# Down projection of the half tiles: transposed product in the free part of the YS bank, fp16 hi/lo split, and a product with the identity to turn it back

A Trainium2 kernel in raw Bass, reviewed for correctness before it was run.

## The reference

~~~python
import numpy as np
import jax
import jax.numpy as jnp
def _softmax(x, axis=-1):
    return jax.nn.softmax(x, axis=axis)
def _gelu(x):
    return jax.nn.gelu(x, approximate=True)
def _silu(x):
    return jax.nn.silu(x)
def _sigmoid(x):
    return jax.nn.sigmoid(x)
def _layernorm(x, axis=-1, eps=1e-05):
    m = jnp.mean(x, axis=axis, keepdims=True)
    v = jnp.var(x, axis=axis, keepdims=True)
    return (x - m) / jnp.sqrt(v + eps)
def _scatter_add(tgt, idx, src, axis=0):
    return tgt.at[idx].add(src)
def _segment_sum(src, seg, n):
    return jax.ops.segment_sum(src, seg, n)
kernel_name = 'mk_seq_preln_d1_jaxref_r4_f75eec'
def setup_inputs(seed: int=0):
    np.random.seed(seed)
    _w = jnp.asarray
    def _L0_attn_setup():
        import jax, jax.numpy as jnp
        import numpy as np
        D_IN = 256
        D_OUT = 256
        key = jax.random.key(seed)
        kx, kq, kk, kv = jax.random.split(key, 4)
        x = jax.random.normal(kx, (4, 512, D_IN), dtype=jnp.float32)
        s = 1.0 / np.sqrt(D_IN)
        Wq = jax.random.uniform(kq, (D_IN, D_OUT), jnp.float32, -s, s)
        Wk = jax.random.uniform(kk, (D_IN, D_OUT), jnp.float32, -s, s)
        Wv = jax.random.uniform(kv, (D_IN, D_OUT), jnp.float32, -s, s)
        return {'x': x, 'Wq': Wq, 'Wk': Wk, 'Wv': Wv}
    _L0_attn_in = _L0_attn_setup()
    def _L0_ffn_setup():
        import jax, jax.numpy as jnp
        import numpy as np
        B, S, H = (2, 512, 256)
        E_ROUTED = 8
        TOP_K = 2
        I = 512
        key = jax.random.key(seed)
        ks = jax.random.split(key, 9)
        s = 0.02
        return {'x': jax.random.normal(ks[0], (B, S, H), dtype=jnp.float32), 'shared_gate': jax.random.normal(ks[1], (I, H), dtype=jnp.float32) * s, 'shared_up': jax.random.normal(ks[2], (I, H), dtype=jnp.float32) * s, 'shared_down': jax.random.normal(ks[3], (H, I), dtype=jnp.float32) * s, 'gate_w': jax.random.normal(ks[4], (E_ROUTED, H, I), dtype=jnp.float32) * s, 'up_w': jax.random.normal(ks[5], (E_ROUTED, H, I), dtype=jnp.float32) * s, 'down_w': jax.random.normal(ks[6], (E_ROUTED, I, H), dtype=jnp.float32) * s, 'router_w': jax.random.normal(ks[7], (E_ROUTED, H), dtype=jnp.float32) * s, 'routing_bias': jnp.zeros((E_ROUTED,), dtype=jnp.float32)}
    _L0_ffn_in = _L0_ffn_setup()
    _d = {'L0_attn_x': _L0_attn_in['x'], 'L0_attn_Wq': _L0_attn_in['Wq'], 'L0_attn_Wk': _L0_attn_in['Wk'], 'L0_attn_Wv': _L0_attn_in['Wv'], 'L0_ffn_shared_gate': _L0_ffn_in['shared_gate'], 'L0_ffn_shared_up': _L0_ffn_in['shared_up'], 'L0_ffn_shared_down': _L0_ffn_in['shared_down'], 'L0_ffn_gate_w': _L0_ffn_in['gate_w'], 'L0_ffn_up_w': _L0_ffn_in['up_w'], 'L0_ffn_down_w': _L0_ffn_in['down_w'], 'L0_ffn_router_w': _L0_ffn_in['router_w'], 'L0_ffn_routing_bias': _L0_ffn_in['routing_bias']}
    _x0 = _d['L0_attn_x']
    _d['L0_attn_x'] = jax.random.normal(jax.random.fold_in(jax.random.key(seed), 1), (8, 512, 256), dtype=_x0.dtype)
    del _x0
    return _d
def reference(L0_attn_x, L0_attn_Wq, L0_attn_Wk, L0_attn_Wv, L0_ffn_shared_gate, L0_ffn_shared_up, L0_ffn_shared_down, L0_ffn_gate_w, L0_ffn_up_w, L0_ffn_down_w, L0_ffn_router_w, L0_ffn_routing_bias):
    def _L0_attn_ref(x, Wq, Wk, Wv):
        import jax, jax.numpy as jnp
        import numpy as np
        D_IN = 256
        D_OUT = 256
        n = x.shape[1]
        q = jnp.einsum('bnd,de->bne', x, Wq)
        k = jnp.einsum('bnd,de->bne', x, Wk)
        v = jnp.einsum('bnd,de->bne', x, Wv)
        scores = jnp.einsum('bqe,bke->bqk', q, k)
        causal = jnp.tril(jnp.ones((n, n), dtype=bool))
        scores = jnp.where(causal, scores, -jnp.inf)
        attn = jax.nn.softmax(scores / jnp.sqrt(jnp.float32(k.shape[-1])), axis=-1)
        return jnp.einsum('bqk,bke->bqe', attn, v)
    def _L0_ffn_ref(x, shared_gate, shared_up, shared_down, gate_w, up_w, down_w, router_w, routing_bias):
        import jax, jax.numpy as jnp
        import numpy as np
        B, S, H = (2, 512, 256)
        E_ROUTED = 8
        TOP_K = 2
        I = 512
        b, s, h = x.shape
        shared = jnp.einsum('bsi,hi->bsh', jax.nn.silu(jnp.einsum('bsh,ih->bsi', x, shared_gate)) * jnp.einsum('bsh,ih->bsi', x, shared_up), shared_down)
        logits = jnp.einsum('bsh,eh->bse', x, router_w) + routing_bias
        probs = jax.nn.sigmoid(logits)
        scores, indices = jax.lax.top_k(probs, TOP_K)
        scores = scores / jnp.sum(scores, axis=-1, keepdims=True)
        t = b * s
        xf = x.reshape(t, h)
        idx = indices.reshape(t, TOP_K)
        sc = scores.reshape(t, TOP_K)
        w = jnp.zeros((t, E_ROUTED), dtype=x.dtype)
        w = w.at[jnp.arange(t)[:, None], idx].add(sc)
        g = jax.nn.silu(jnp.einsum('th,ehi->tei', xf, gate_w))
        u = jnp.einsum('th,ehi->tei', xf, up_w)
        combined = jnp.einsum('tei,eih,te->th', g * u, down_w, w)
        return shared + combined.reshape(b, s, h)
    x = L0_attn_x
    x = x + _L0_attn_ref(_layernorm(x, axis=-1), L0_attn_Wq, L0_attn_Wk, L0_attn_Wv)
    x = x + _L0_ffn_ref(_layernorm(x, axis=-1), L0_ffn_shared_gate, L0_ffn_shared_up, L0_ffn_shared_down, L0_ffn_gate_w, L0_ffn_up_w, L0_ffn_down_w, L0_ffn_router_w, L0_ffn_routing_bias)
    return x
_drawn_inputs = setup_inputs
def setup_inputs(seed=0):
    import zlib
    import numpy as np
    out = dict(_drawn_inputs(seed))
    spreads = {'L0_ffn_routing_bias': (0.0, 0.8)}
    factors = {'L0_ffn_gate_w': 3.398,
     'L0_ffn_up_w': 3.355,
     'L0_ffn_down_w': 3.355,
     'L0_ffn_router_w': 3.923,
     'L0_ffn_shared_gate': 2.858,
     'L0_ffn_shared_up': 2.692,
     'L0_ffn_shared_down': 2.703}
    for name, (base, spread) in spreads.items():
        noise = np.random.default_rng([zlib.crc32(name.encode()), seed]).standard_normal(out[name].shape)
        drawn = base * np.exp(spread * noise) if base else spread * noise
        out[name] = jnp.asarray(drawn.astype(out[name].dtype))
    for name, factor in factors.items():
        out[name] = (out[name] * factor).astype(out[name].dtype)
    return out
~~~

## The kernel before

This version passed the check below.

Parts that the change does not touch are left out, as marked.

~~~python
from contextlib import ExitStack
import concourse.bass as bass
from concourse import mybir
F32 = mybir.dt.float32
F16 = mybir.dt.float16
U8 = mybir.dt.uint8
BF16 = mybir.dt.bfloat16
I32 = mybir.dt.int32
ALU = mybir.AluOpType
ACT = mybir.ActivationFunctionType
X = mybir.AxisListType.X
ds = bass.ds
P = 128
B, S, D = 8, 512, 256
T = B * S
E, TOPK, I = 8, 2, 512
NB = S // P
KD = D // P
KI = I // P
NP = NB * (NB + 1) // 2
TT = 256
HP = P // 2
UNITS = (TOPK * T - E) // HP + E
PAIRS = (TOPK * T // HP - 3 * E) // 4
HALVES = E - 1
QUADS = (TOPK * T // HP - 7 * E) // 8
MORE = PAIRS - 2 * QUADS
EARLY = 2 * (QUADS - 1)
SINGLES = (UNITS - 4 * PAIRS - HALVES) // 2
TAB = PAIRS + SINGLES + HALVES
EPS = 1e-5
WS = 16.0
NEG = -1e30
FAR = float(1 << 20)
MAT = KD * I
WJ = 3 * MAT
CH = WJ // 4
CHUNKS = 4
REG = T + P
SPARE = E * REG
ROWS = (E + 1) * REG
RW = 2 * D + 2 * (1 + E)
RC = RW // 2
SHARED = T // TT
GROUPS = PAIRS // 2
FILL = 3
SILU = SHARED - 2
FIRST_ADDS = (("pair", 0), ("single", 0), ("single", 1), ("pair", 1), ("single", 2), ("single", 3), ("single", 4),
              ("pair", 2))
FIRST_SINGLES, FIRST_HALF = 6, 2
# ... lines 51 to 60 left out
ALL_ADDS, ADDED = added()
# ... lines 62 to 71 left out
def wait(eng, sem, value):
    if isinstance(value, int) and value <= 0:
        return
    eng.wait_ge(sem, value)
def gate(eng, sem, value, passed):
    if isinstance(value, int) and value <= 0:
        return
# ... lines 79 to 90 left out
def build(nc, x, wq_t, wk_t, wv, w_all, router, bias, out):
    with ExitStack() as ctx:
        ctx.enter_context(nc.allow_low_precision(reason="sums of whole numbers below 2^24, written as int32"))
        def sb(name, width, dt):
            return ctx.enter_context(nc.sbuf_tensor(name, [P, width], dt))
        def sem(name):
            return ctx.enter_context(nc.semaphore(name))
        rows = nc.dram_tensor("rows", [ROWS, RC], I32, kind="Internal").ap()
# ... lines 99 to 157 left out
        spare = w[:, E * 2 * WJ:(E + 1) * 2 * WJ]
        xn2t_odd = spare[:, 0:2 * KD * S]
        xn32b = spare[:, 2048:4096].bitcast(F32)
        stats1 = spare[:, 4096:4096 + 2 * NB * 6].bitcast(F32)
        phl1 = spare[:, 5632:6144]
        ident32 = spare[:, 4144:4144 + 2 * P].bitcast(F32)
        h_odd = p32[:, :].bitcast(F16)
        xt = xn2t
        xs_t = ptr
        th_s = xn32
        h_s = xnrow
        ht = v
        ysb = (p32, phl[:, :].bitcast(F32))
        aux = wm[:, 0:16 * (1 + E)].bitcast(I32)
        aux_s = wm[:, 16 * (1 + E):24 * (1 + E)].bitcast(I32)
        ysb_s = tt[:, :].bitcast(F32)
        tabs = phl[:, :].bitcast(F32)
        tio, oh, ot = (tabs[:, i * PAIRS * E:(i + 1) * PAIRS * E] for i in range(3))
        tf = tabs[:, 3 * PAIRS * E:3 * PAIRS * E + 16 * E]
        ti = tabs[:, 3 * PAIRS * E + 16 * E:3 * PAIRS * E + 21 * E].bitcast(I32)
        tsum = tabs[:, 3 * PAIRS * E + 21 * E:3 * PAIRS * E + 21 * E + 2 * PAIRS]
        xh = x1[:, 0:4 * P].bitcast(F16)
        aux_h = x1[:, 4 * P:4 * P + 2 * (1 + E)].bitcast(I32)
        yh = x1[:, 8 * P:8 * P + 2 * D]
        th_h = th_s[:, 512:768]
        h_h = h_s[:, 1024:1536]
        bank = [ctx.enter_context(nc.psum_tensor(f"bank{i}", [P, 512], F32)) for i in range(8)]
        G, U, Y = [bank[0], bank[2]], [bank[1], bank[3]], bank[4]
        PT0, PT1, PT2 = bank[5], bank[6], bank[7]
        GS, US, YS = bank[6], bank[7], bank[5]
        T_BANK, V_BANK, S_BANK, PV_BANK = (PT0, PT1), (U[0], U[1]), (G[1], PT0, PT1, PT2), (G[0], PT2)
        c_rdy = sem("c_rdy")
        c_dve = sem("c_dve")
        c_pad = sem("c_pad")
        small_in = sem("small_in")
        x_in = [sem(f"x_in{b}") for b in range(B)]
        qk_in = sem("qk_in")
        wv_in = sem("wv_in")
        prep_mm = sem("prep_mm")
        wv_hi, rw_hi, wm_hi = sem("wv_hi"), sem("rw_hi"), sem("wm_hi")
        wv_lo, rw_lo, wm_lo, bias_rdy = sem("wv_lo"), sem("rw_lo"), sem("wm_lo"), sem("bias_rdy")
        w_in = [sem("w_in0"), sem("w_in1")]
        w_scaled, w_hi = sem("w_scaled"), sem("w_hi")
        w_lo = sem("w_lo")
        dump_in = sem("dump_in")
        ln1, ln2 = sem("ln1"), sem("ln2")
        shift1, shift2 = sem("shift1"), sem("shift2")
        rstd1_rdy, rstd2_rdy = sem("rstd1_rdy"), sem("rstd2_rdy")
        xn_put = sem("xn_put")
# ... lines 207 to 226 left out
        r_exp, r_dve = sem("r_exp"), sem("r_dve")
        px_mm, px_dve = sem("px_mm"), sem("px_dve")
        sidx_rdy = sem("sidx_rdy")
        rows_zero = sem("rows_zero")
        rows_in = [sem("rows_in0"), sem("rows_in1")]
        cnt_mm = sem("cnt_mm")
        tab, tab2, tab3 = sem("tab"), sem("tab2"), sem("tab3")
        tio_rdy = sem("tio_rdy")
        gu_mm = sem("gu_mm")
        f_tanh, f_sg, f_h, f_hi, f_lo = sem("f_tanh"), sem("f_sg"), sem("f_h"), sem("f_hi"), sem("f_lo")
        dn_mm = sem("dn_mm")
        y_read, y_first = sem("y_read"), sem("y_first")
        xt_in = [sem("xt_in0"), sem("xt_in1")]
        xs_in = [sem("xs_in0"), sem("xs_in1")]
        ax_in = [sem(f"ax_in{i}") for i in range(4)]
        as_in = [sem(f"as_in{i}") for i in range(4)]
        gs_mm, ds_mm = sem("gs_mm"), sem("ds_mm")
        fs_tanh, fs_h, fs_hi, fs_lo = (sem(f"fs_{n}") for n in ("tanh", "h", "hi", "lo"))
        hs_in = sem("hs_in")
        ys_read = sem("ys_read")
        xh_in = [sem("xh_in0"), sem("xh_in1")]
        ah_in = [sem("ah_in0"), sem("ah_in1")]
        gh_mm, dh_mm, yh_read = sem("gh_mm"), sem("dh_mm"), sem("yh_read")
        fh_tanh, fh_h, fh_hi, fh_lo = (sem(f"fh_{n}") for n in ("tanh", "h", "hi", "lo"))
        y_out = sem("y_out")
        out_done = sem("out_done")
        sp_past, pool_past, dve_past, act_past = (sem(f"{n}_past") for n in ("sp", "pool", "dve", "act"))
        R_STEPS = 13
        LN_STEPS = 6
        T_STEPS, T2_STEPS, T3_STEPS = 20, 28, 26
        ROWS_PER = TOPK * NB * 16
        R_MASK = 7
        AW = 2 * (1 + E)
        def at(q):
            return q * (q + 1) // 2
        def p_parts(q):
            if q == 1:
                return phl1, 0
            return phl, (0, None, 2 * P, 8 * P)[q]
        def p_part(q, lo):
            t, o = p_parts(q)
            n = (q + 1) * P
            return t[:, o + lo * n:o + (lo + 1) * n]
        def scattered(b):
            return ROWS_PER * (b // 2 + 1)
        def xn2t_of(b):
            return xnt if b == B - 1 else (xn2t, xn2t_odd)[b % 2]
        def xnt_of(b):
            return xn2t_odd if b == 1 else xnt
        XN_BANK = (PT1, PT2)
# ... lines 277 to 291 left out
        PARTS = (Y, GS)
        LAST_CHUNKS = ((G[1], U[1]), (US, YS))
        def blk(t3):
            return t3.rearrange("p (n d) -> p n d", n=NB)
        def w_ap(j, part, off, n):
            at_ = part * WJ + off
            if isinstance(j, int):
                return w[:, j * (2 * WJ) + at_:j * (2 * WJ) + at_ + n]
            return w[:, :].bitcast(U8)[:, ds(j * (4 * WJ) + 2 * at_, 2 * n)].bitcast(F16)
        PASSES = ((0, 0), (0, 1), (1, 0))
        block = ctx.enter_context(nc.Block())
        @block.sync
        def _(sp):
# ... lines 305 to 314 left out
            def xn_transpose(b):
                if b >= B:
                    return
                if b != 1:
                    wait(sp, s_mm, NB * (1 if b == 2 else b))
                sp.wait_ge(xn_lo, b)
                sp.dma_start_transpose(xnt_of(b)[:, :].rearrange("p (n r) -> p n r", r=P),
# ... lines 322 to 340 left out
            def out_base(b):
# ... lines 342 to 344 left out
                sp.dma_start(out[ds(b * S, S), :].rearrange("(n p) d -> p n d", p=P),
                             blk(x1[:, ds(b * (NB * D), NB * D)])).then_inc(out_done, 16)
            x_load(0)
            sp.dma_start(v[:, 0:1024].bitcast(F32).rearrange("p (k d) -> p k d", k=KD),
# ... lines 349 to 433 left out
            def load_pair_rows(row, ring, read):
                slot = ring % 2
                free_rows(read)
                sp.dma_start_transpose(
                    xt[:, slot * 4 * TT:(slot + 1) * 4 * TT].rearrange("p (c r) -> p c r", r=TT),
                    rows[ds(row, TT), 0:D].bitcast(F16)).then_inc(xt_in[slot], 16)
            def load_pair_aux(row, ring, seen, used):
                gate(sp, ax_in[ring], seen, sp_past)
# ... lines 442 to 445 left out
            def load_single_rows(row, slot, read):
                gate(sp, gs_mm, read, sp_past)
                sp.dma_start_transpose(
                    xs_t[:, slot * 4 * P:(slot + 1) * 4 * P].rearrange("p (c r) -> p c r", r=P),
                    rows[ds(row, P), 0:D].bitcast(F16)).then_inc(xs_in[slot], 16)
            def load_single_aux(row, slot, seen, used):
                gate(sp, as_in[slot], seen, sp_past)
# ... lines 453 to 457 left out
            def load_half_rows(m):
# ... lines 459 to 461 left out
                sp.dma_start_transpose(
                    xh[:, m % 2 * 4 * P:(m % 2 + 1) * 4 * P].rearrange("p (c r) -> p c r", r=P),
                    rows[ds(half_row(m), P), 0:D].bitcast(F16)).then_inc(xh_in[m % 2], 16)
            def load_half_aux(m):
                if m >= HALVES:
# ... lines 467 to 469 left out
                sp.dma_start(aux_h[0:HP, m % 2 * (1 + E):(m % 2 + 1) * (1 + E)],
                             rows[ds(half_row(m), HP), D:RC]).then_inc(ah_in[m % 2], 16)
            def hs_transpose(k, slot):
                gate(sp, ds_mm, k - 1, sp_past)
                gate(sp, fs_lo, k + 1, sp_past)
                sp.dma_start_transpose(
                    ht[:, slot * 8 * P:(slot + 1) * 8 * P].rearrange("p (c r) -> p c r", r=P),
                    h_s[:, 0:4 * TT]).then_inc(hs_in, 16)
            def first_groups():
                load_single_rows(single_row(2), 0, 1)
# ... lines 480 to 501 left out
                sp.wait_ge(tab3, T3_STEPS)
                sp.wait_ge(out_done, 16 * B)
                load_half_rows(0)
            def group(i):
                par = i % 2
                if i + 3 < SINGLES:
# ... lines 508 to 541 left out
        def _(pool):
# ... lines 543 to 603 left out
            def w_low(g):
                j, c = divmod(g, CHUNKS)
                pool.wait_ge(w_hi, g + 1)
                cc.tensor_tensor(w_ap(j, 1, c * CH, CH), wst[:, (g % 2) * CH:(g % 2 + 1) * CH],
                                 w_ap(j, 0, c * CH, CH), ALU.subtract).then_inc(w_lo, 1)
            def put_idx(b):
                if b < 0:
# ... lines 611 to 617 left out
            def scatter(b, first, last):
# ... lines 619 to 624 left out
                for m in range(first, last):
                    n = m % NB
                    cc.indirect_dma_start(
                        rows, bass.IndirectOffsetOnAxis(ap=sidx_of(b)[:, m:m + 1], axis=0),
                        xrow[b % 2][:, n * RW:(n + 1) * RW].bitcast(I32), None).then_inc(rows_in[b % 2], 16)
            def zero_rows():
                pool.wait_ge(c_dve, 1)
# ... lines 632 to 720 left out
            w_low(35)
            def add_rows(index, part):
                cc.indirect_dma_start(out, bass.IndirectOffsetOnAxis(ap=index, axis=0), part, None,
                                      compute_op=ALU.add).then_inc(y_out, 16)
# ... lines 725 to 739 left out
            def y_add_half(m):
# ... lines 741 to 744 left out
                add_rows(aux_h[0:HP, col:col + 1], yh[0:HP, m % 2 * D:(m % 2 + 1) * D])
            def group(i):
                y_add(2 * i - 1)
                if 0 <= i - FIRST_HALF - 1 < HALVES:
# ... lines 749 to 760 left out
            def first_groups():
# ... lines 762 to 768 left out
                y_add(2)
            pool.wait_ge(out_done, 16 * B)
            pool.wait_ge(dump_in, 16)
            first_groups()
# ... lines 773 to 778 left out
        def _(act):
            a = nc.scalar
            def copy(o, i, scale=1.0):
                return a.activation(o, i, ACT.Copy, scale=scale)
            def w_scale(g):
                piece = wst[:, (g % 2) * CH:(g % 2 + 1) * CH]
                act.wait_ge(w_in[g % 2], 16 * (g // 2 + 1))
                copy(piece, piece, WS).then_inc(w_scaled, 1)
            def w_high(g):
                j, c = divmod(g, CHUNKS)
                act.wait_ge(w_scaled, g + 1)
                if g == E * CHUNKS:
# ... lines 791 to 793 left out
                    act.wait_ge(ln1, B * LN_STEPS)
                copy(w_ap(j, 0, c * CH, CH), wst[:, (g % 2) * CH:(g % 2 + 1) * CH]).then_inc(w_hi, 1)
            def xn_normalise(b):
                if b >= B:
# ... lines 798 to 806 left out
            def xn_high(b):
# ... lines 808 to 810 left out
                wait(act, xnt_in, 16 * b - 16)
                copy(xnrow[:, :].rearrange("p (n c) -> p n c", n=NB)[:, :, 0:D], blk(xn32[:, :])).then_inc(xn_hi, 1)
            def gate_fn(t):
                return (ACT.Silu, 0.0, 1.0 / WS) if by_silu(t) else (ACT.Tanh, 0.0, 0.5 / WS)
# ... lines 815 to 820 left out
            def split_h(t, half):
# ... lines 822 to 825 left out
                if shared and t == 1:
                    act.wait_ge(dump_in, 16)
                wait(act, dn_mm, t * 2 - (4 if shared else 2) + half + 1)
                copy((h_of_tile(t) if shared else h)[:, half * 512:(half + 1) * 512],
                     th[:, half * 512:(half + 1) * 512]).then_inc(f_hi, 1)
            def ffn_half(t, half):
                tanh(t, half)
                split_h(t, half)
            def t_high(b, m):
# ... lines 835 to 839 left out
                wait(act, s_mm, b * NB)
                copy(tt[:, m * S:(m + 1) * S], T_BANK[m][:, :]).then_inc(t_hi, 1)
            def v_high(b, m):
                if b >= B:
                    return
                act.wait_ge(v_mm, 2 * b + m + 1)
                wait(act, pv_mm, 2 * b)
                copy(v[:, m * S:(m + 1) * S], V_BANK[m][:, :]).then_inc(v_hi, 1)
            def exp_of(b, q):
                n = (q + 1) * P
# ... lines 850 to 855 left out
            def p_high(b, q):
                act.wait_ge(s_exp, NB * b + q + 1)
                wait(act, pt_in[q], 16 * b)
                copy(p_part(q, 0), S_BANK[q][:, 0:(q + 1) * P]).then_inc(p_hi, 1)
            def logits_exp(r):
                if r < 0:
# ... lines 862 to 890 left out
            def last_xn2_t_high(k):
                act.wait_ge(x7_mm, 2)
                act.wait_ge(s_mm, NB * B)
                copy(xnt4[:, :, k, :], bank3(XN_BANK[k])).then_inc(x7_hi, 1)
            def first_xn_high(k):
                act.wait_ge(xn0_mm, 2)
                copy(xnt4[:, :, k, :], bank3(XN_BANK[k])).then_inc(xn0_hi, 1)
            def wv_high():
                act.wait_ge(wv_in, 16)
                copy(wvs[:, 0:KD * D], tt[:, 0:1024].bitcast(F32), WS).then_inc(wv_hi, 1)
            def router_high():
                act.wait_ge(small_in, 32)
                copy(rw[:, 0:KD * E], tt[:, 1024:1024 + 2 * KD * E].bitcast(F32), WS).then_inc(rw_hi, 1)
            def wm_high():
                act.wait_ge(prep_mm, 1)
                copy(wm[:, 0:KD * D], PT0[:, :], WS).then_inc(wm_hi, 1)
            xn_normalise(0)
            wv_high()
# ... lines 909 to 1123 left out
            def single_h(k):
# ... lines 1125 to 1128 left out
                wait(act, hs_in, 16 * k)
                copy(h_s[:, 0:512], th_s[:, 0:512]).then_inc(fs_hi, 1)
            def first_groups():
                ffn_half(SHARED, 0)
# ... lines 1133 to 1147 left out
                ffn_half(SHARED + 2, 1)
                single_h(4)
                ffn_half(SHARED + 3, 0)
                y_copy_single(3, 3, 16, 0)
                act.wait_ge(tab3, T3_STEPS)
                y_copy(2, 2, 16, 0)
                single_h(5)
                ffn_half(SHARED + 3, 1)
                y_copy_single(4, 0, 32, 48)
            def y_copy_half(m):
                slot = m % 2
                j = expert(PAIRS + SINGLES + m)
                gate(act, ah_in[slot], 16 * (m // 2) + 16, act_past)
                gate(act, y_out, after("half", m - 2), act_past)
                gate(act, dh_mm, m + 1, act_past)
                a.activation(yh[0:HP, slot * D:(slot + 1) * D], YS[0:HP, 0:D], ACT.Copy,
                             scale=score(aux_h[0:HP, :], j, slot * (1 + E))).then_inc(yh_read, 1)
            def half_h(m):
                act.wait_ge(gh_mm, m + 1)
                wait(act, fh_lo, m)
                a.activation(th_h, GS[:, 0:TT], ACT.Silu, scale=1.0 / WS).then_inc(fh_tanh, 1)
                act.wait_ge(fh_h, m + 1)
                wait(act, dh_mm, m)
                copy(h_h[:, 0:TT], th_h).then_inc(fh_hi, 1)
            def ffn_half_and(t, half, *entries):
                tanh(t, half)
                for n in entries:
                    expert(n)
                split_h(t, half)
            def y_copy_of(n):
                y_copy(n, n % 4, 16 * (n // 4) + 16, after("pair", n - 4))
            def group(i):
                t = 2 * i + SHARED
                ffn_half_and(t, 0, 2 * i - 1)
                y_copy_of(2 * i - 1)
                if 0 <= i - FIRST_HALF - 1 < HALVES:
                    y_copy_half(i - FIRST_HALF - 1)
                ffn_half_and(t, 1, *[PAIRS + i + 3] * (i + 3 < SINGLES))
                if i + 3 < SINGLES:
                    k = i + 3
                    y_copy_single(k, k % 2, 16 * (k // 2), after("single", k - 4 if k < 6 else k - 2))
                if i + 4 < SINGLES:
                    single_h(i + 4)
                ffn_half_and(t + 1, 0, 2 * i)
                y_copy_of(2 * i)
                if i - FIRST_HALF < HALVES:
                    half_h(i - FIRST_HALF)
                ffn_half_and(t + 1, 1, *[PAIRS + SINGLES + i - FIRST_HALF] * (i - FIRST_HALF < HALVES))
            def copy_parts(n, ring, j):
                for c, done in enumerate((y_first, y_read)):
                    act.wait_ge(dn_mm, n * 2 + (2 * SHARED + 1) + c)
                    a.activation(y_part(ring, c), PARTS[c][:, 0:D], ACT.Copy,
                                 scale=score(aux[:, :], j, ring * AW + c * (1 + E))).then_inc(done, 1)
            def last_group():
                n = PAIRS - 1
                t = SHARED + n
                ffn_half_and(t - 1, 0, n - 2)
                y_copy_of(n - 2)
                ffn_half_and(t - 1, 1, n - 1)
                ffn_half_and(t, 0, n)
                act.wait_ge(ax_in[(n - 1) % 4], 16 * ((n - 1) // 4) + 16)
# ... lines 1209 to 1216 left out
                for c in range(2):
                    act.wait_ge(f_h, t * 2 + 2 + c)
                    copy(h[:, 512 + c * TT:512 + (c + 1) * TT], th[:, 512 + c * TT:512 + (c + 1) * TT]).then_inc(f_hi, 1)
                act.wait_ge(ax_in[n % 4], 16 * (n // 4) + 16)
                act.wait_ge(y_out, after("pair", n - 4))
# ... lines 1222 to 1227 left out
        def _(dve):
# ... lines 1229 to 1232 left out
            d.memset(cumh[:, :], 0.0).then_inc(c_dve, 1)
            def low(o, full, hi, scale=None):
                if scale is None:
                    return d.tensor_tensor(o, full, hi, ALU.subtract)
# ... lines 1237 to 1243 left out
            def aggregate(b, i, lns, shifted, tile):
# ... lines 1245 to 1250 left out
                d.tensor_scalar(ve[i][:, :], mv[i][:, :].rearrange("p (n c) -> p n c", c=2)[:, :, 1],
                                EPS, None, ALU.add).then_inc(lns, 1)
            def shift(i, o, done):
                d.scalar_tensor_tensor(out=o[:, :], in0=mv[i][:, :].rearrange("p (n c) -> p n c", c=2)[:, :, 0],
# ... lines 1255 to 1284 left out
            def first_xn_low(k):
                dve.wait_ge(xn0_hi, k + 1)
                low(xnt4[:, :, KD + k, :], bank3(XN_BANK[k]), xnt4[:, :, k, :]).then_inc(xn0_lo, 1)
            def wv_low():
                dve.wait_ge(wv_hi, 1)
                low(wvs[:, KD * D:2 * KD * D], tt[:, 0:1024].bitcast(F32), wvs[:, 0:KD * D], WS).then_inc(wv_lo, 1)
            def router_low():
                dve.wait_ge(rw_hi, 1)
                low(rw[:, KD * E:2 * KD * E], tt[:, 1024:1024 + 2 * KD * E].bitcast(F32), rw[:, 0:KD * E],
                    WS).then_inc(rw_lo, 1)
            def wm_low():
                dve.wait_ge(wm_hi, 1)
                low(wm[:, KD * D:2 * KD * D], PT0[:, :], wm[:, 0:KD * D], WS).then_inc(wm_lo, 1)
            def bias_rows():
                dve.wait_ge(small_in, 32)
# ... lines 1300 to 1367 left out
            def ffn_up(t, half):
                if isinstance(t, int) and t < 0:
                    return
                tb = th[:, half * 512:(half + 1) * 512]
                dve.wait_ge(f_tanh if by_silu(t) else f_sg, t * 2 + half + 1)
                d.scalar_tensor_tensor(out=tb, in0=tb, scalar=1.0 / WS if by_silu(t) else 0.5 / (WS * WS),
                                       in1=U[half][:, :], op0=ALU.mult,
                                       op1=ALU.mult).then_inc(f_h, 1)
            def ffn_half(t, half):
                ffn_gate(t, half)
                ffn_up(t, half)
            def ffn_low(t, half):
                if isinstance(t, int) and t < 0:
                    return
# ... lines 1382 to 1392 left out
            def last_xn2_t_low(k):
                dve.wait_ge(x7_hi, k + 1)
                low(xnt4[:, :, KD + k, :], bank3(XN_BANK[k]), xnt4[:, :, k, :]).then_inc(x7_lo, 1)
            def last_xn2_low(h2):
                dve.wait_ge(xn2_hi, 2 * B - 2 + h2 + 1)
                r0 = xrow[(B - 1) % 2][:, :].rearrange("p (n c) -> p n c", n=NB)[:, 2 * h2:2 * h2 + 2]
                low(r0[:, :, D:2 * D], blk(xn32[:, :])[:, 2 * h2:2 * h2 + 2], r0[:, :, 0:D]).then_inc(xn2_lo, 1)
            def t_low(b, m):
                if b >= B:
# ... lines 1402 to 1422 left out
            def p_low(b, q):
                dve.wait_ge(p_hi, NB * b + q + 1)
                low(p_part(q, 1), S_BANK[q][:, 0:(q + 1) * P], p_part(q, 0)).then_inc(p_lo, 1)
            def row_sums(b):
                dve.wait_ge(s_exp, NB * b + NB)
                d.tensor_scalar(s16[:, :], sums[:, :], WS, None, ALU.mult).then_inc(sum_dve, 1)
                dve.wait_ge(sum_dve, 2 * b + 1)
                d.reciprocal(rs[:, :], s16[:, :]).then_inc(sum_dve, 1)
# ... lines 1431 to 1443 left out
            CNT = PT2[0:1, 0:E]
# ... lines 1445 to 1760 left out
            ffn_gate(15, 0)
            ffn_up(15, 0)
            ffn_gate(15, 1)
            ffn_up(15, 1)
            ffn_low(15, 0)
            ffn_low(15, 1)
            add_shared(14)
            table_of_singles()
            def single_h(k):
                tb = th_s[:, 0:512]
                dve.wait_ge(fs_tanh, k + 1)
                d.scalar_tensor_tensor(out=tb, in0=tb, scalar=1.0 / WS, in1=US[:, :], op0=ALU.mult,
                                       op1=ALU.mult).then_inc(fs_h, 1)
                dve.wait_ge(fs_hi, k + 1)
                low(h_s[:, 512:1024], tb, h_s[:, 0:512]).then_inc(fs_lo, 1)
            def ffn(t, half):
                ffn_half(t, half)
                ffn_low(t, half)
            def half_h(m):
                dve.wait_ge(fh_tanh, m + 1)
                d.scalar_tensor_tensor(out=th_h, in0=th_h, scalar=1.0 / WS, in1=US[:, 0:TT], op0=ALU.mult,
                                       op1=ALU.mult).then_inc(fh_h, 1)
                dve.wait_ge(fh_hi, m + 1)
                low(h_h[:, TT:2 * TT], th_h, h_h[:, 0:TT]).then_inc(fh_lo, 1)
            def group(i, single=True, half=True):
                t = 2 * i + SHARED
                ffn(t, 0)
                ffn(t, 1)
                if single:
                    single_h(i + 4)
                ffn(t + 1, 0)
                if half:
                    half_h(i - FIRST_HALF)
                ffn(t + 1, 1)
            def last_half():
                t = SHARED + PAIRS - 1
                for c in range(2):
                    tb = th[:, 512 + c * TT:512 + (c + 1) * TT]
                    dve.wait_ge(f_tanh, t * 2 + 2 + c)
                    d.scalar_tensor_tensor(out=tb, in0=tb, scalar=1.0 / WS, in1=LAST_CHUNKS[c][1][:, 0:TT],
                                           op0=ALU.mult, op1=ALU.mult).then_inc(f_h, 1)
                for c in range(2):
                    dve.wait_ge(f_hi, t * 2 + 2 + c)
                    low(h[:, 1536 + c * TT:1536 + (c + 1) * TT], th[:, 512 + c * TT:512 + (c + 1) * TT],
                        h[:, 512 + c * TT:512 + (c + 1) * TT]).then_inc(f_lo, 1)
            add_shared(SHARED - 1)
            ffn(SHARED, 0)
            ffn(SHARED, 1)
            single_h(0)
            ffn(SHARED + 1, 0)
            single_h(1)
            single_h(2)
            ffn(SHARED + 1, 1)
            table_of_halves()
            ffn(SHARED + 2, 0)
            table_of_pairs()
            single_h(3)
            ffn(SHARED + 2, 1)
            single_h(4)
            ffn(SHARED + 3, 0)
            single_h(5)
            ffn(SHARED + 3, 1)
            with dve.Fori(2, SINGLES - 4) as i:
                group(i)
            group(SINGLES - 4, single=False)
            for i in range(SINGLES - 3, GROUPS - 1):
                group(i, single=False, half=False)
            ffn(SHARED + PAIRS - 2, 0)
            ffn(SHARED + PAIRS - 2, 1)
            ffn(SHARED + PAIRS - 1, 0)
            last_half()
        @block.tensor
        def _(pe):
            mm = nc.tensor.matmul
            def wm_product():
                pe.wait_ge(qk_in, 32)
                for m in range(KD):
                    for k in range(KD):
                        ins = mm(PT0[:, m * D:(m + 1) * D],
                                 v[:, 0:1024].bitcast(F32)[:, k * D + m * P:k * D + (m + 1) * P],
                                 v[:, 1024:2048].bitcast(F32)[:, k * D:(k + 1) * D], start=(k == 0), stop=(k == KD - 1))
                ins.then_inc(prep_mm, 1)
            def xn4(b):
                return xnt_of(b).rearrange("p (n c r) -> p n c r", n=NB, r=P)
            def xn24(b):
                return xn2t_of(b).rearrange("p (n c r) -> p n c r", n=NB, r=P)
            def gate_up(t, half, j, moving, shape3, covered=False, mats=(0, 1)):
                if not covered:
                    pe.wait_ge(f_h, t * 2 - 2 + half + 1)
                for m in mats:
                    o = (G[half], U[half])[m]
# ... lines 1852 to 1921 left out
            def prefix(r):
# ... lines 1923 to 1932 left out
                mm(o[:, c:c + NB * E].rearrange("p (n e) -> p n e", e=E), ones[:, :],
                   cumh[:, :].unsqueeze(1).to_broadcast([P, NB, E]), start=False, stop=True).then_inc(px_mm, 1)
            def pv(b, first, last):
                if first == 0:
# ... lines 1937 to 1994 left out
            def scores(b, first, last):
                for q in range(first, last):
# ... lines 1997 to 2013 left out
                    mm(o[:, q * P:n * P], ident[:, :], maskb[:, :], start=False, stop=True,
                       skip_group_check=True).then_inc(s_mm, 1)
            def shared_gate_up(t, half):
                c, i = divmod(t, 2)
                if t == 0 and half == 0:
                    pe.wait_ge(w_lo, CHUNKS)
                if i == 0:
                    if half == 0:
                        xn2_ready(c)
                        pe.wait_ge(x1_put, NB * min(c + 1, B - 1) + 2)
                    elif c + 2 < B:
                        pe.wait_ge(p_lo, NB * (c + 2) + 1)
# ... lines 2026 to 2031 left out
            def shared_down(t, first, last):
                c, i = divmod(t, 2)
                if first == 0:
                    if i == 0 and c + 2 <= B:
                        pe.wait_ge(lg_read, min(c + 2, B - 1))
                    if t == 0:
                        pe.wait_ge(px_dve, 1)
# ... lines 2039 to 2041 left out
            def counts():
                pe.wait_ge(x1_put, NB * B)
                pe.wait_ge(px_dve, 3 * B - 1)
                mm(PT2[:, 0:E], ones[:, :], cumh[:, :], start=True, stop=True).then_inc(cnt_mm, 1)
            wm_product()
            first_transposes(1)
# ... lines 2048 to 2135 left out
            def expert(entry):
                if entry not in numbers:
                    numbers[entry] = pe.value_load(w_tab[0:1, ds(place(entry), 1)], min_val=0, max_val=E)
                return numbers[entry]
            def single_gate_up(k, slot, cnt, halves_done=None):
                j = expert(k + PAIRS)
                pe.wait_ge(xs_in[slot], cnt)
# ... lines 2143 to 2153 left out
                ins.then_inc(gs_mm, 1)
            def single_down(k, slot, halves_read=None):
                j = expert(k + PAIRS)
                pe.wait_ge(hs_in, 16 * k + 16)
# ... lines 2158 to 2205 left out
                expert(4)
                gate_up(t + 3, 1, expert(3), pair_moving(1), False)
                single_down(4, 0)
            def half_gate_up(m, slot, cnt, singles, chunks):
                j = expert(m + (PAIRS + SINGLES))
                if 0 in chunks:
                    pe.wait_ge(xh_in[slot], cnt)
                    pe.wait_ge(fs_h, singles)
                    wait(pe, fh_h, m)
                for i in chunks:
                    for mat, o in enumerate((GS, US)):
                        cnt = 0
                        for k in range(KD):
                            for ws, ms in PASSES:
                                c = (slot * 4 + ms * KD + k) * P
                                ins = mm(o[:, i * HP:(i + 1) * HP], w_ap(j, ws, mat * MAT + k * I + i * P, P),
                                         xh[:, c:c + HP], start=(cnt == 0), stop=(cnt == 3 * KD - 1))
                                cnt += 1
                if KI - 1 in chunks:
                    ins.then_inc(gh_mm, 1)
            def half_down(m, singles):
                j = expert(m + (PAIRS + SINGLES))
                pe.wait_ge(fh_lo, m + 1)
                pe.wait_ge(ys_read, singles)
                wait(pe, yh_read, m)
                cnt = 0
                for i in range(KI):
                    for hs, ws in PASSES:
                        ins = mm(YS[:, 0:D], h_s[:, 1024 + (hs * KI + i) * HP:1024 + (hs * KI + i) * HP + P],
                                 w_ap(j, ws, 2 * MAT + i * D, D), start=(cnt == 0), stop=(cnt == 3 * KI - 1))
                        cnt += 1
                ins.then_inc(dh_mm, 1)
            def group(i):
                t, par, passed = 2 * i + SHARED, i % 2, i - FIRST_HALF
                pe.wait_ge(xt_in[0], 16 * i + 16)
                gate_up(t, 0, expert(2 * i), pair_moving(0), False)
                expert(2 * i + 1)
                down(t - 1, expert(2 * i - 1))
                if 0 < passed <= HALVES:
                    half_down(passed - 1, min(i + 3, SINGLES))
                gate_up(t, 1, expert(2 * i), pair_moving(0), False)
                if i + 4 < SINGLES:
                    expert(PAIRS + i + 4)
                if i + 3 < SINGLES:
                    single_down(i + 3, 1 - par, passed or None)
                if i + 4 < SINGLES:
                    single_gate_up(i + 4, par, 8 * i + (48 - 8 * par), passed or None)
                if passed < HALVES:
                    expert(PAIRS + SINGLES + passed)
                def between(*chunks):
                    if passed < HALVES:
                        half_gate_up(passed, par, 8 * i - 8 * par, min(i + 5, SINGLES), chunks)
                pe.wait_ge(xt_in[1], 16 * i + 16)
                gate_up(t + 1, 0, expert(2 * i + 1), pair_moving(1), False)
                expert(2 * i + 2)
                pe.wait_ge(y_read, t)
                down_half(t, 0, expert(2 * i), Y)
                between(0)
                down_half(t, 1, expert(2 * i), Y)
                between(1)
                gate_up(t + 1, 1, expert(2 * i + 1), pair_moving(1), False, mats=(0,))
                between(2, 3)
                gate_up(t + 1, 1, expert(2 * i + 1), pair_moving(1), False, covered=True, mats=(1,))
            def down_parts(t, j, pieces):
                pe.wait_ge(y_read, t)
                for low, chunks, parts in pieces:
                    pe.wait_ge(f_lo, t * 2 + low)
                    for a in parts:
                        for i in chunks:
# ... lines 2275 to 2281 left out
            def last_gate_up(t, j, moving):
                pe.wait_ge(f_h, t * 2)
                pe.wait_ge(ys_read, SINGLES)
                pe.wait_ge(yh_read, HALVES)
                for i, banks in enumerate(LAST_CHUNKS):
                    for m, o in enumerate(banks):
# ... lines 2288 to 2294 left out
            def last_group():
# ... lines 2296 to 2304 left out
                pe.wait_ge(fs_h, SINGLES)
                pe.wait_ge(fh_h, HALVES)
                down_parts(t, j0, ((1, (0, 1), (0, 1)), (2, (2, 3), (0, 1))))
                last_gate_up(t + 1, j1, pair_moving(1))
# ... lines 2309 to 2317 left out
def kernel(**inputs):
# ... lines 2319 to 2339 left out
    aps = {n: nc.dram_tensor(n, a.shape, F32, kind="ExternalInput").ap() for n, a in arrays.items()}
    out = nc.dram_tensor("out", (T + P, D), F32, kind="ExternalOutput").ap()
# ... lines 2342 to 2345 left out
~~~

## The change

A half tile holds only 64 tokens, yet its down projection streamed 256 weight columns for each of 12 products. The change makes the weights stationary and streams the 64 token columns, so Y comes out transposed in `YS[:, D:D+P]`. ScalarE and VectorE split it into fp16 high and low parts in `yt`, and TensorE multiplies those by an fp16 identity to put rows of tokens back in `YS[:, 0:D]`. The first step moves ahead of `down(t - 1, ...)`, so the split overlaps that product.

~~~diff
--- before.py
+++ after.py
@@ -178,8 +178,10 @@
         tsum = tabs[:, 3 * PAIRS * E + 21 * E:3 * PAIRS * E + 21 * E + 2 * PAIRS]
         xh = x1[:, 0:4 * P].bitcast(F16)
         aux_h = x1[:, 4 * P:4 * P + 2 * (1 + E)].bitcast(I32)
         yh = x1[:, 8 * P:8 * P + 2 * D]
+        yt = x1[:, 12 * P:14 * P + P].bitcast(F16)
+        ident16 = x1[:, 16 * P:16 * P + P // 2].bitcast(F16)
         th_h = th_s[:, 512:768]
         h_h = h_s[:, 1024:1536]
         bank = [ctx.enter_context(nc.psum_tensor(f"bank{i}", [P, 512], F32)) for i in range(8)]
         G, U, Y = [bank[0], bank[2]], [bank[1], bank[3]], bank[4]
@@ -247,8 +249,9 @@
         xh_in = [sem("xh_in0"), sem("xh_in1")]
         ah_in = [sem("ah_in0"), sem("ah_in1")]
         gh_mm, dh_mm, yh_read = sem("gh_mm"), sem("dh_mm"), sem("yh_read")
         fh_tanh, fh_h, fh_hi, fh_lo = (sem(f"fh_{n}") for n in ("tanh", "h", "hi", "lo"))
+        yt_mm, yt_hi, yt_lo, id16_rdy = (sem(n) for n in ("yt_mm", "yt_hi", "yt_lo", "id16_rdy"))
         y_out = sem("y_out")
         out_done = sem("out_done")
         sp_past, pool_past, dve_past, act_past = (sem(f"{n}_past") for n in ("sp", "pool", "dve", "act"))
         R_STEPS = 13
@@ -1168,21 +1171,27 @@
                 a.activation(th_h, GS[:, 0:TT], ACT.Silu, scale=1.0 / WS).then_inc(fh_tanh, 1)
                 act.wait_ge(fh_h, m + 1)
                 wait(act, dh_mm, m)
                 copy(h_h[:, 0:TT], th_h).then_inc(fh_hi, 1)
-            def ffn_half_and(t, half, *entries):
+            def yt_high(m):
+                act.wait_ge(yt_mm, m + 1)
+                wait(act, dh_mm, m)
+                copy(yt[:, 0:P], YS[:, D:D + P]).then_inc(yt_hi, 1)
+            def ffn_half_and(t, half, *entries, back=None):
                 tanh(t, half)
                 for n in entries:
                     expert(n)
+                if back is not None:
+                    yt_high(back)
                 split_h(t, half)
             def y_copy_of(n):
                 y_copy(n, n % 4, 16 * (n // 4) + 16, after("pair", n - 4))
             def group(i):
-                t = 2 * i + SHARED
-                ffn_half_and(t, 0, 2 * i - 1)
+                t, m = 2 * i + SHARED, i - FIRST_HALF - 1
+                ffn_half_and(t, 0, 2 * i - 1, back=m if 0 <= m < HALVES else None)
                 y_copy_of(2 * i - 1)
-                if 0 <= i - FIRST_HALF - 1 < HALVES:
-                    y_copy_half(i - FIRST_HALF - 1)
+                if 0 <= m < HALVES:
+                    y_copy_half(m)
                 ffn_half_and(t, 1, *[PAIRS + i + 3] * (i + 3 < SINGLES))
                 if i + 3 < SINGLES:
                     k = i + 3
                     y_copy_single(k, k % 2, 16 * (k // 2), after("single", k - 4 if k < 6 else k - 2))
@@ -1781,11 +1790,17 @@
                 d.scalar_tensor_tensor(out=th_h, in0=th_h, scalar=1.0 / WS, in1=US[:, 0:TT], op0=ALU.mult,
                                        op1=ALU.mult).then_inc(fh_h, 1)
                 dve.wait_ge(fh_hi, m + 1)
                 low(h_h[:, TT:2 * TT], th_h, h_h[:, 0:TT]).then_inc(fh_lo, 1)
-            def group(i, single=True, half=True):
+            def yt_low(m):
+                dve.wait_ge(yt_hi, m + 1)
+                low(yt[:, P:2 * P], YS[:, D:D + P], yt[:, 0:P]).then_inc(yt_lo, 1)
+            def group(i, single=True, half=True, back=True):
                 t = 2 * i + SHARED
-                ffn(t, 0)
+                ffn_half(t, 0)
+                if back:
+                    yt_low(i - FIRST_HALF - 1)
+                ffn_low(t, 0)
                 ffn(t, 1)
                 if single:
                     single_h(i + 4)
                 ffn(t + 1, 0)
@@ -1819,13 +1834,17 @@
             single_h(4)
             ffn(SHARED + 3, 0)
             single_h(5)
             ffn(SHARED + 3, 1)
-            with dve.Fori(2, SINGLES - 4) as i:
+            dve.wait_ge(out_done, 16 * B)
+            d.memset(yt[:, 2 * P:2 * P + HP], 0.0).then_inc(id16_rdy, 1)
+            d.tensor_copy(ident16, ident[:, :]).then_inc(id16_rdy, 1)
+            group(FIRST_HALF, back=False)
+            with dve.Fori(FIRST_HALF + 1, SINGLES - 4) as i:
                 group(i)
             group(SINGLES - 4, single=False)
             for i in range(SINGLES - 3, GROUPS - 1):
-                group(i, single=False, half=False)
+                group(i, single=False, half=False, back=i - FIRST_HALF - 1 < HALVES)
             ffn(SHARED + PAIRS - 2, 0)
             ffn(SHARED + PAIRS - 2, 1)
             ffn(SHARED + PAIRS - 1, 0)
             last_half()
@@ -2226,24 +2245,40 @@
             def half_down(m, singles):
                 j = expert(m + (PAIRS + SINGLES))
                 pe.wait_ge(fh_lo, m + 1)
                 pe.wait_ge(ys_read, singles)
+                wait(pe, yt_lo, m)
+                for a in range(2):
+                    cnt = 0
+                    for i in range(KI):
+                        for ws, hs in PASSES:
+                            ins = mm(YS[:, D + a * HP:D + (a + 1) * HP],
+                                     w_ap(j, ws, 2 * MAT + i * D + a * P, P),
+                                     h_h[:, (hs * KI + i) * HP:(hs * KI + i + 1) * HP], start=(cnt == 0),
+                                     stop=(cnt == 3 * KI - 1))
+                            cnt += 1
+                ins.then_inc(yt_mm, 1)
+            def half_back(m):
+                if m == 0:
+                    pe.wait_ge(id16_rdy, 2)
+                pe.wait_ge(yt_lo, m + 1)
                 wait(pe, yh_read, m)
-                cnt = 0
-                for i in range(KI):
-                    for hs, ws in PASSES:
-                        ins = mm(YS[:, 0:D], h_s[:, 1024 + (hs * KI + i) * HP:1024 + (hs * KI + i) * HP + P],
-                                 w_ap(j, ws, 2 * MAT + i * D, D), start=(cnt == 0), stop=(cnt == 3 * KI - 1))
-                        cnt += 1
+                for a in range(2):
+                    for part in range(2):
+                        c = part * P + a * HP
+                        ins = mm(YS[:, a * P:(a + 1) * P], yt[:, c:c + P], ident16, start=(part == 0),
+                                 stop=(part == 1))
                 ins.then_inc(dh_mm, 1)
             def group(i):
                 t, par, passed = 2 * i + SHARED, i % 2, i - FIRST_HALF
                 pe.wait_ge(xt_in[0], 16 * i + 16)
                 gate_up(t, 0, expert(2 * i), pair_moving(0), False)
                 expert(2 * i + 1)
+                if 0 < passed <= HALVES:
+                    half_down(passed - 1, min(i + 3, SINGLES))
                 down(t - 1, expert(2 * i - 1))
                 if 0 < passed <= HALVES:
-                    half_down(passed - 1, min(i + 3, SINGLES))
+                    half_back(passed - 1)
                 gate_up(t, 1, expert(2 * i), pair_moving(0), False)
                 if i + 4 < SINGLES:
                     expert(PAIRS + i + 4)
                 if i + 3 < SINGLES:
~~~

## The check

The check is the build for the chip, then a run in the instruction-level simulator with its race detector on. The run must end, and the outputs must be finite and agree with the reference within bounds. The ways it can end:

A. it passes
B. a data race: two accesses to the same memory (SBUF, PSUM or DRAM) that nothing orders, a PSUM bank conflict among them
C. a semaphore race: a wait that different increments can meet, or an increment or clear that is not ordered with a wait and can change what the wait sees
D. deadlock or hang: instructions wait on each other for ever, whether the build finds the cycle, the simulator stops, or the run times out
E. NaN or inf turns up in an output or on the way
F. wrong values: finite, but they differ from the reference by more than the check allows
G. a read of memory that was never written or still holds another tile's data, or an access out of bounds
H. the build refuses the kernel: no space, an operand or instruction that the hardware rules do not allow, or a check of the builder such as low-precision accumulation
I. the chip stops the program with an error

## The review, before the run

Constants: PAIRS 26, SINGLES 12, HALVES 7, GROUPS 13, FIRST_HALF 2, SHARED 16.

**YS bank (bank 5), the main risk.** PE, ACT and DVE all touch it.
- `half_down(m)` runs in group i = m+3 and waits `ys_read` for min(i+3, 12). That covers the copy of single i+2, the last one written there.
- Its `yh_read` wait moved to `half_back`, so the copy of half m-1 might still be reading the bank. In group i-1, `single_down(i + 3, 1 - par, passed or None)` gets m as its halves count. Its body is not shown, but it overwrites the columns that copy reads. Independently, ACT issues `y_copy_half(m-1)` before `y_copy_single(m+5)`, and `ys_read` ≥ m+6 needs the latter. For m=6 the value is 12, from group 8, after half 5's copy. Closed.
- ACT reads `YS[:, D:D+P]` after `yt_mm`, and DVE reads it after `yt_hi`. PE writes the bank again only after `yt_lo` ≥ m+1. ACT's final read waits `dh_mm`.
- The next `single_down` follows `half_back`. `last_gate_up` waits `yh_read` 7, and PE has by then seen `yt_lo` 7.
- Accumulation groups are sequential, each with its own start and stop. A later start clears written-bits but not finished data, as in `half_gate_up`.

**Counts.**
- `yt_mm` and `dh_mm` rise once each in PE groups 3..9. ACT's `0 <= m < HALVES` covers the same groups.
- DVE runs group 2 without back, the loop over 3..7 (m 0..4), group 8 (m 5) and group 9 (6 < 7, so m 6). Groups 10 and 11 are off. That is seven on every engine.
- Singles 6..11 and halves 0..6 on DVE are unchanged by peeling group 2.
- `id16_rdy` gets 2 from one engine, and the wait is for 2.

**Deadlock.**
- ACT waits `yt_mm` after `tanh(t,0)`. PE issues `half_down` right after `gate_up(t,0)`; its waits need only group i-1 work.
- DVE reaches `yt_low` after `ffn_half(t,0)`, which needs no `split_h`. ACT's `split_h(t,0)` may need `down(t-1)`, which PE issues before `half_back`. No cycle.
- DVE's new `out_done` wait follows `add_shared(SHARED - 1)`. SP and Pool already wait on it by this stage, and ACT's `y_copy_single(4, 0, 32, 48)` already depends on the adds behind it.

**SBUF.**
- `yh` ends at x1 column 1536; `yt` is 1536..1920 and `ident16` 2048..2112. All lie in x1, which is free after `out_done`.
- ACT's first write to `yt` is ordered through DVE's `out_done` wait, `fh_lo`, then `yt_mm`.
- `yt` is rewritten only after `dh_mm` ≥ m on ACT, and on DVE through `yt_hi`. `h_h` reuse still waits `dh_mm`, now raised later.

**Reads and layout.**
- Stationary slices start at 0, 64, 128 and 192. The last ends at 320, exactly where the zeroed pad `yt[:, 2 * P:2 * P + HP]` ends.
- Each slice has the wanted 64 tokens first. The rest of each slice lands in rows 64..127, which `YS[0:HP, 0:D]` does not read.
- `w_ap(..., 2 * MAT + i * D + a * P, P)` gives [I, d], and times [I, 64] it gives [d, token]. The identity product gives [token, d] in columns a*128. A dynamic stationary weight is already used in `half_gate_up`.

**Numerics.** YS holds 16·y, roughly 16 rms and perhaps 100 at the extremes, far below fp16 overflow. The hi/lo pair keeps about 22 bits, and the identity products add in fp32. The three passes are the same ones.

**Build.** Matmul operands are both fp16. DVE takes one PSUM input. Outputs fit one bank. Four more semaphores should fit.

**Least trust:** `d.tensor_copy(ident16, ident[:, :])`. The declaration of `ident` is not shown; it must still hold a unit identity after attention. `scores` uses it as one with `maskb`, and no alias that is shown overlays it.

A 89%, B 4%, C 1%, D 2%, E 0.5%, F 2%, G 0.5%, H 1%, I 0%.

Forecast: A.

## The result

The version passed the check. It also gave the right result on a Trainium2 chip.

## An earlier try

An earlier version of this change produced NaN or inf:

~~~text
NonfiniteError: x1 has 124 nan elements, 0.7568359375%
~~~

From that version to this one:

~~~diff
--- before.py
+++ after.py
@@ -1830,18 +1830,19 @@
             ffn(SHARED + 2, 0)
             table_of_pairs()
             single_h(3)
             ffn(SHARED + 2, 1)
             single_h(4)
             ffn(SHARED + 3, 0)
             single_h(5)
             ffn(SHARED + 3, 1)
             dve.wait_ge(out_done, 16 * B)
+            d.memset(yt[:, 2 * P:2 * P + HP], 0.0).then_inc(id16_rdy, 1)
             d.tensor_copy(ident16, ident[:, :]).then_inc(id16_rdy, 1)
             group(FIRST_HALF, back=False)
             with dve.Fori(FIRST_HALF + 1, SINGLES - 4) as i:
                 group(i)
             group(SINGLES - 4, single=False)
             for i in range(SINGLES - 3, GROUPS - 1):
                 group(i, single=False, half=False, back=i - FIRST_HALF - 1 < HALVES)
             ffn(SHARED + PAIRS - 2, 0)
             ffn(SHARED + PAIRS - 2, 1)
@@ -2252,19 +2253,19 @@
                         for ws, hs in PASSES:
                             ins = mm(YS[:, D + a * HP:D + (a + 1) * HP],
                                      w_ap(j, ws, 2 * MAT + i * D + a * P, P),
                                      h_h[:, (hs * KI + i) * HP:(hs * KI + i + 1) * HP], start=(cnt == 0),
                                      stop=(cnt == 3 * KI - 1))
                             cnt += 1
                 ins.then_inc(yt_mm, 1)
             def half_back(m):
                 if m == 0:
-                    pe.wait_ge(id16_rdy, 1)
+                    pe.wait_ge(id16_rdy, 2)
                 pe.wait_ge(yt_lo, m + 1)
                 wait(pe, yh_read, m)
                 for a in range(2):
                     for part in range(2):
                         c = part * P + a * HP
                         ins = mm(YS[:, a * P:(a + 1) * P], yt[:, c:c + P], ident16, start=(part == 0),
                                  stop=(part == 1))
                 ins.then_inc(dh_mm, 1)
             def group(i):
~~~

## Which parts matter

Each of these was run through the same check:

- the change without its part at lines 1823 to 1827 (from `with dve.Fori(2, SINGLES - 4) as i:`) of the kernel before: produced NaN or inf ("NonfiniteError: x1 has 224 nan elements, 1.3671875%")
- the change without its part at lines 2230 to 2245 (from `wait(pe, yh_read, m)`) of the kernel before: deadlocked ("DeadlockException: Deadlock detected! / simulate(): machine quiescent with 8 timeline(s) still parked — deadlock: /   core 0 I-1012: parked on SemWait { wait: SyncWait { sync_type: semaphore, id: 187, ant_name: Some("gu_mm"), wait_mode: sem_ge_imm, wait_value: Some(48), wait_reg: None }, receive_overhead_ns: 0 }")

## Why

The version holds because every slot of the new chain in the `YS` bank has a writer and a semaphore, and because all of each stationary slice is written.

**The pad of `yt`: decided by a run.** The slices `yt[:, c:c + P]` start at 0, 64, 128 and 192. The high and low parts end at 256, so only the slice 192..319 goes past them. `d.memset(yt[:, 2 * P:2 * P + HP], 0.0)` writes 256..319, and `pe.wait_ge(id16_rdy, 2)` orders it.

The earlier try lacked that memset and waited for 1. It stopped with "x1 has 124 nan elements, 0.7568359375%". That is 124 of 16384, the size of one 128 x 128 operand. The leftovers were most likely fp32 values of `x1` read as fp16. Their products would land only in rows 64..127, which `YS[0:HP, 0:D]` never reads, yet the check still stopped.

**Group 2 without `yt_low`.** Half 0 is multiplied down in group 3, so `yt_low` has nothing to do in group 2. `group(FIRST_HALF, back=False)` skips it.

With the part at lines 1823 to 1827 removed, group 2 calls `yt_low(-1)`. Its wait is for 0 and passes, and it reads `yt[:, 0:P]` before any write through `yt`. The run gave 224 NaN, again out of 16384. TensorE's slices cannot be the reader, since `id16_rdy` is then never raised. This place is inferred. The removed part also held the pad, the identity and the `out_done` wait, so the run does not weigh them singly.

**`yt_mm`: decided by a run.** With lines 2230 to 2245 put back, nothing increments `yt_mm`. In code order on ScalarE in group 3, `tanh(t, 0)` comes first, then `yt_high(0)`, then `split_h(t, 0)`, then `y_copy_of`. ScalarE parks at `act.wait_ge(yt_mm, m + 1)`.

On VectorE, `yt_low(0)` follows `ffn_half(t, 0)` and waits for `yt_hi`. On TensorE, `pe.wait_ge(y_read, t)` comes later in the group and needs ScalarE's copies. The printed `gu_mm` wait for 48 fits the last gate and up product of tile 23, also in group 3, if the count is two a tile. That would make it a consequence. The tool line does not name its engine.

**Order on ScalarE.** `yt_high` stands before `y_copy_half`, which waits for `dh_mm`. Swapped, ScalarE would wait for `half_back`, which waits for `yt_lo`, which needs `yt_hi` from behind that same wait (not run).

**The bank.** `half_down(m)` no longer waits for `yh_read`. In group m+3 it waits for `ys_read` ≥ m+6. The last of these is the copy of single m+5, which ScalarE issues in group m+2 after `y_copy_half(m-1)`. So PE does not write while that copy reads. The wait for `fh_lo` ≥ m+1 gives the same order, because `half_h(m)` comes after both copies on ScalarE in group m+2.

**Written-bits.** In `half_back`, `part` is the inner loop, so each sum finishes before the next start. The Trainium skill's page on PSUM says a first matmul clears the bits of the whole bank on its quadrants. On a chip, with the loops swapped, the second start would clear the first sum's bits, and in columns 0..127 the low part would overwrite the high part (not run).

**Counts.** VectorE calls `yt_low` in groups 3..7, 8 and 9, which is seven, as on TensorE and ScalarE.

Not settled: whether VectorE's `out_done` wait is needed by itself, and the declaration of `ident`, which lies in lines left out. The passing outputs show only that its copy served as an identity.

## On a chip

The stated chip run gave the right result, so nothing shown is open for that run. Bank 5, which PE, ACT and DVE share, is where a missing wait would matter on a chip: the PSUM skill page says overlapping accesses to one bank and quadrant raise an error and can return wrong data, and here the semaphores in the code, together with each engine's program order, prevent that.

## The review in hindsight

The forecast was right. The step that decided it was working out the slice ends: "The last ends at 320, exactly where the zeroed pad" ends. The earlier try failed for want of exactly that pad.

The count "DVE runs group 2 without back" through group 9 was the second deciding step, and the run without that part is consistent with it. The bank argument did not rest on the hidden body of `single_down`. It used ScalarE's issue order and `ys_read` ≥ m+6.

One real weakness: the review noted that the extra columns land in rows that nobody reads, but did not say that this would not excuse unwritten columns. The check stops on NaN in an operand of a plain matmul like this one, whether or not the product is used. The place named least trusted was the copy into `ident16`, because the declaration of `ident` is not shown, while the place that had failed before was the pad.

## What to carry to other kernels

When a matmul slice is wider than the data it needs, compute the end of the last slice and find the write that covers it; the earlier try failed on columns whose products nobody reads. When a pipelined step is added to a shared loop, check the first trip, where its index may be -1: a wait for 0 passes and the step reads old bytes. When a product is split into two steps, check that every new semaphore has its increment on each trip that waits for it.
